# A change to a kernel

A Trainium2 kernel in raw Bass. Each change is traced through the code before it is run; then its result is given, and at the end why.

## The inputs

The reference program's inputs, by name, type and shape:

~~~text
dense_ctx: float32 [2048, 16]
ids: int32 [2048, 32]
tbl_0: float32 [1000, 64]
tbl_1: float32 [1000, 64]
tbl_2: float32 [1000, 64]
tbl_3: float32 [1250, 64]
tbl_4: float32 [1250, 64]
tbl_5: float32 [1250, 64]
tbl_6: float32 [1250, 64]
tbl_7: float32 [1000, 64]
tbl_8: float32 [12500, 64]
tbl_9: float32 [125000, 64]
tbl_10: float32 [1250, 64]
tbl_11: float32 [1250, 64]
tbl_12: float32 [1000, 64]
tbl_13: float32 [1000, 64]
tbl_14: float32 [12500, 64]
tbl_15: float32 [125000, 64]
tbl_16: float32 [1250, 64]
tbl_17: float32 [125000, 64]
tbl_18: float32 [1250, 64]
tbl_19: float32 [12500, 64]
tbl_20: float32 [1250, 64]
tbl_21: float32 [12500, 64]
tbl_22: float32 [12500, 64]
tbl_23: float32 [1250, 64]
tbl_24: float32 [1000, 64]
tbl_25: float32 [1250, 64]
tbl_26: float32 [1000, 64]
tbl_27: float32 [1250, 64]
tbl_28: float32 [1250, 64]
tbl_29: float32 [12500, 64]
tbl_30: float32 [1250, 64]
tbl_31: float32 [1250, 64]
W_top1: float32 [512, 512]
b_top1: float32 [512]
W_top2: float32 [512, 256]
b_top2: float32 [256]
W_top3: float32 [256, 1]
L0_rec_kernel: float32 [64, 496, 64]
~~~

## The kernel

This version passes the check below.

~~~python
import numpy as np
import concourse.bass as bass
import concourse.mybir as mybir
from contextlib import ExitStack
F32 = mybir.dt.float32
F32R = mybir.dt.float32r
I32 = mybir.dt.int32
ALU = mybir.AluOpType
ACT = mybir.ActivationFunctionType
P = 128
B, FIELDS, D = 2048, 32, 64
DENSE = 16
H1, H2 = 512, 256
CHUNK = 512
CHUNKS = B // CHUNK
TILES = CHUNK // P
IDS_HALF = FIELDS // 2
GROUPS = [(j, k) for j in range(1, FIELDS) for k in range((j + 1) // 2)]
NG = len(GROUPS)
PAIRS = NG // 2
QUADS = NG // 4
BLOCKS = 2 * NG // P
QUADS_PER_BLOCK = QUADS // BLOCKS
FIRST = {j: GROUPS.index((j, 0)) for j in range(1, FIELDS)}
LAST = {j: FIRST[j] + (j + 1) // 2 - 1 for j in range(1, FIELDS)}
K_BLOCK = 1024
K_BLOCKS = NG * P // K_BLOCK
LANDING = 8
PRODUCT_SLOTS = 4
def transpose_before_pair(f):
    return 0 if f <= 2 else FIRST[f - 1] // 2 + 1
def z_row(q):
    return P * (q // 64) + 32 * (q % 4) + 2 * (q % 64 // 4)
def build(nc, ids, dense_t, tables, kern, w1, b1, w2, b2, w3, out):
    z_dram = nc.dram_tensor("z_scratch", [CHUNKS, BLOCKS, P, CHUNK], F32, kind="Internal").ap()
    ctx = ExitStack()
    with ctx:
        def sem(name):
            return ctx.enter_context(nc.semaphore(name))
        def sb(name, shape, dt=F32, on=ctx):
            return on.enter_context(nc.sbuf_tensor(name, shape, dt))
        selector = sb("selector", [P, 62])
        identity = sb("identity", [P, P])
        b1_sb = sb("b1_sb", [P, H1 // P])
        b2_sb = sb("b2_sb", [P, H2 // P])
        w3_sb = sb("w3_sb", [P, H2 // P])
        ids_sb = [sb(f"ids_sb{h}", [P, TILES, IDS_HALF], I32) for h in range(2)]
        pair_phase = ExitStack()
        k_split = sb("k_split", [P, NG * P], F32R, pair_phase)
        xt = sb("xt", [P, FIELDS // 2, CHUNK], F32, pair_phase)
        x_hi = sb("x_hi", [P, 2, CHUNK], F32R, pair_phase)
        x_lo = sb("x_lo", [P, 2, CHUNK], F32R, pair_phase)
        landing = sb("landing", [P, LANDING, TILES, D], F32, pair_phase)
        product = sb("product", [P, PRODUCT_SLOTS, 2, CHUNK], F32, pair_phase)
        k_raw = product[:, 0:2].rearrange("p a b n -> p a (b n)")
        doubled = sb("doubled", [P, 2, TILES, 2, D], F32, pair_phase)
        z_stage = sb("z_stage", [P, CHUNK], F32, pair_phase)
        pair_phase.close()
        mlp_phase = ExitStack()
        w1_sb = sb("w1_sb", [P, H1 // P, H1], F32, mlp_phase)
        w2_sb = sb("w2_sb", [P, H1 // P, H2], F32, mlp_phase)
        z_sb = sb("z_sb", [P, CHUNKS, BLOCKS, CHUNK], F32, mlp_phase)
        h1_sb = sb("h1_sb", [P, 2, H1 // P, CHUNK], F32, mlp_phase)
        h2_sb = sb("h2_sb", [P, CHUNKS, H2 // P, CHUNK], F32, mlp_phase)
        y_sb = sb("y_sb", [P, CHUNK], F32, mlp_phase)
        mlp_phase.close()
        mlp_bytes = 4 * (4 * H1 + 4 * H2 + CHUNKS * BLOCKS * CHUNK + 2 * 4 * CHUNK + CHUNKS * 2 * CHUNK + CHUNK)
        mlp_free_pair = -(-mlp_bytes // (4 * P)) // 2 + 1
        t_ps = ctx.enter_context(nc.psum_tensor("t_ps", [P, 2, 2, CHUNK], F32))
        x_ps = ctx.enter_context(nc.psum_tensor("x_ps", [P, 2, CHUNK], F32))
        z_ps = ctx.enter_context(nc.psum_tensor("z_ps", [P, 2, CHUNK], F32))
        ids_loaded = [sem(f"ids_loaded{h}") for h in range(2)]
        gathered = [sem(f"gathered{s}") for s in range(LANDING)]
        doubles_made = sem("doubles_made")
        transposed = sem("transposed")
        lo_made = sem("lo_made")
        xt_copied = sem("xt_copied")
        t_done = sem("t_done")
        products_done = sem("products_done")
        summed = sem("summed")
        z_copied = sem("z_copied")
        z_stored = sem("z_stored")
        k_loaded = [sem(f"k_loaded{s}") for s in range(2)]
        k_rounded = sem("k_rounded")
        k_split_done = sem("k_split_done")
        fields_started = sem("fields_started")
        identity_zeroed = sem("identity_zeroed")
        selector_zeroed = sem("selector_zeroed")
        constants = sem("constants")
        small_loaded = sem("small_loaded")
        w_loaded = sem("w_loaded")
        z_loaded = [sem(f"z_loaded{c}") for c in range(CHUNKS)]
        dense_loaded = [sem(f"dense_loaded{c}") for c in range(CHUNKS)]
        l1_done = sem("l1_done")
        h1_made = sem("h1_made")
        l2_done = sem("l2_done")
        h2_made = sem("h2_made")
        l3_done = sem("l3_done")
        y_made = sem("y_made")
        y_stored = sem("y_stored")
        block = ctx.enter_context(nc.Block())
        @block.sync
        def _(sp):
            def load_ids(c, h):
                rows = ids[bass.ds(c * CHUNK, CHUNK), h * IDS_HALF:(h + 1) * IDS_HALF]
                sp.dma_start(ids_sb[h][:], rows.rearrange("(t p) f -> p t f", p=P)).then_inc(ids_loaded[h], 16)
            load_ids(0, 0)
            load_ids(0, 1)
            for n in range(K_BLOCKS):
                if n >= 2:
                    sp.wait_ge(k_split_done, n - 1)
                for half in range(2):
                    sp.dma_start(k_raw[half * D:(half + 1) * D, n % 2, :],
                                 kern[:, n * K_BLOCK:(n + 1) * K_BLOCK]).then_inc(k_loaded[n % 2], 16)
            sp.dma_start(b1_sb[:], b1.rearrange("(p m) -> p m", p=P)).then_inc(small_loaded, 16)
            sp.dma_start(b2_sb[:], b2.rearrange("(p m) -> p m", p=P)).then_inc(small_loaded, 16)
            sp.dma_start(w3_sb[:], w3.rearrange("(p m) -> p m", p=P)).then_inc(small_loaded, 16)
            def chunk(c, more):
                for b in range(BLOCKS):
                    sp.wait_ge(z_copied, (c + 1) * BLOCKS + b + 1)
                    sp.dma_start(z_dram[bass.ds(c, 1), b].rearrange("a p n -> (a p) n"), z_stage[:])\
                      .then_inc(z_stored, 16)
                    if more and b == 0:
                        sp.wait_ge(transposed, (c + 1) * FIELDS + IDS_HALF)
                        load_ids(c + 1, 0)
                if more:
                    sp.wait_ge(transposed, (c + 2) * FIELDS)
                    load_ids(c + 1, 1)
            with sp.Fori(0, CHUNKS - 1) as c:
                chunk(c, True)
            chunk(CHUNKS - 1, False)
            sp.wait_ge(y_made, CHUNKS)
            sp.dma_start(out.rearrange("(c n) o -> c (n o)", c=CHUNKS), y_sb[0:97:32, :]).then_inc(y_stored, 16)
            sp.wait_ge(y_stored, 16)
        @block.gpsimd
        def _(pool):
            pool.memset(identity[:], 0.0).then_inc(identity_zeroed, 1)
            pool.wait_ge(identity_zeroed, 1)
            pool.affine_select(out=identity[:], in_=identity[:], compare_op=ALU.not_equal, fill=1.0, base=0,
                               pattern=[[-1, P]], channel_multiplier=1).then_inc(constants, 1)
            with pool.Fori(0, CHUNKS) as c:
                for f in range(FIELDS):
                    h, col = f // IDS_HALF, f % IDS_HALF
                    if col == 0:
                        pool.wait_ge(ids_loaded[h], (c + 1) * 16)
                    pool.wait_ge(doubles_made, (c + 1) * FIELDS + f - LANDING + 1)
                    pool.sem_inc(fields_started, 1)
                    for t in range(TILES):
                        pool.indirect_dma_start(
                            out=landing[:, f % LANDING, t, :], out_offset=None, in_=tables[f][:, :],
                            in_offset=bass.IndirectOffsetOnAxis(ap=ids_sb[h][:, t, col:col + 1], axis=0),
                        ).then_inc(gathered[f % LANDING], 16)
            pool.wait_ge(t_done, CHUNKS * PAIRS + mlp_free_pair)
            pool.dma_start(w1_sb[:], w1.rearrange("(k p) n -> p k n", p=P)).then_inc(w_loaded, 16)
            pool.dma_start(w2_sb[:], w2.rearrange("(k p) n -> p k n", p=P)).then_inc(w_loaded, 16)
            def load_z(c):
                pool.wait_ge(z_stored, 16 * BLOCKS * (c + 1))
                pool.dma_start(z_sb[:, c], z_dram[c].rearrange("b p n -> p b n")).then_inc(z_loaded[c], 16)
            def load_dense(c):
                pool.wait_ge(z_loaded[c], 16)
                for m in range(DENSE):
                    row = z_row(LAST[2 * m + 1]) + 1
                    pool.dma_start(z_sb[row % P:row % P + 1, c, row // P, :],
                                 dense_t[m:m + 1, c * CHUNK:(c + 1) * CHUNK]).then_inc(dense_loaded[c], 16)
            for c in range(CHUNKS - 1):
                load_z(c)
            for c in range(CHUNKS - 1):
                load_dense(c)
            load_z(CHUNKS - 1)
            load_dense(CHUNKS - 1)
        @block.tensor
        def _(pe):
            pe.sem_inc(transposed, FIELDS)
            pe.sem_inc(t_done, PAIRS)
            pe.sem_inc(summed, QUADS)
            pe.wait_ge(constants, 3)
            def transpose_field(c, f):
                pe.wait_ge(doubles_made, (c + 1) * FIELDS + f + 1)
                pe.wait_ge(xt_copied, (c + 1) * FIELDS + f - 1)
                pe.wait_ge(lo_made, (c + 1) * (FIELDS - 1) + (f - 2 if f >= 2 else f - 1))
                for t in range(TILES):
                    last = pe.transpose(x_ps[:, f % 2, t * P:(t + 1) * P],
                                        doubled[:, f % 2, t].rearrange("p a d -> p (a d)"), identity[:])
                last.then_inc(transposed, 1)
            def contract_pair(c, p):
                pe.wait_ge(products_done, (c + 1) * PAIRS + p - 1)
                for g in range(2):
                    q = 2 * p + g
                    j, k = GROUPS[q]
                    if k == 0:
                        pe.wait_ge(lo_made, (c + 1) * (FIELDS - 1) + j)
                    if q % (K_BLOCK // P) == 0:
                        pe.wait_ge(k_split_done, q // (K_BLOCK // P) + 1)
                    w = k_split[:, q * P:(q + 1) * P]
                    pe.matmul(t_ps[:, p % 2, g, :], w, x_hi[:, j % 2, :], start=True, stop=False)
                    last = pe.matmul(t_ps[:, p % 2, g, :], w, x_lo[:, j % 2, :], start=False, stop=True)
                last.then_inc(t_done, 1)
            def sum_quad(c, Q):
                b, r = Q // QUADS_PER_BLOCK, Q % QUADS_PER_BLOCK
                if r == 0:
                    pe.wait_ge(z_copied, (c + 1) * BLOCKS + b - 1)
                pe.wait_ge(products_done, (c + 1) * PAIRS + 2 * Q + 2)
                for s in range(4):
                    last = pe.matmul(z_ps[32 * s:32 * s + 32, b % 2, :], selector[:, 30 - 2 * r:62 - 2 * r],
                                     product[:, (2 * Q + s // 2) % PRODUCT_SLOTS, s % 2, :],
                                     start=(r == 0), stop=(r == QUADS_PER_BLOCK - 1), skip_group_check=True)
                last.then_inc(summed, 1)
            with pe.Fori(0, CHUNKS) as c:
                for p in range(PAIRS):
                    for f in range(FIELDS):
                        if transpose_before_pair(f) == p:
                            transpose_field(c, f)
                    contract_pair(c, p)
                    if p % 2 and p > 1:
                        sum_quad(c, p // 2 - 1)
                sum_quad(c, QUADS - 1)
            pe.wait_ge(w_loaded, 32)
            pe.wait_ge(small_loaded, 48)
            def layer1(c):
                pe.wait_ge(z_loaded[c], 16)
                pe.wait_ge(dense_loaded[c], 16 * DENSE)
                for m in range(H1 // P):
                    if c:
                        pe.wait_ge(h1_made, (c - 1) * 4 + m + 1)
                    for k in range(BLOCKS):
                        last = pe.matmul(t_ps[:, m // 2, m % 2, :], w1_sb[:, k, m * P:(m + 1) * P],
                                         z_sb[:, c, k, :], start=(k == 0), stop=(k == BLOCKS - 1))
                    last.then_inc(l1_done, 1)
            def layer2(c):
                pe.wait_ge(h1_made, (c + 1) * 4)
                for m in range(H2 // P):
                    if c:
                        pe.wait_ge(h2_made, (c - 1) * 2 + m + 1)
                    for k in range(H1 // P):
                        last = pe.matmul(x_ps[:, m, :], w2_sb[:, k, m * P:(m + 1) * P],
                                         h1_sb[:, c % 2, k, :], start=(k == 0), stop=(k == H1 // P - 1))
                    last.then_inc(l2_done, 1)
            layer1(0)
            for c in range(CHUNKS):
                if c + 1 < CHUNKS:
                    layer1(c + 1)
                layer2(c)
            pe.wait_ge(h2_made, CHUNKS * 2)
            pe.wait_ge(z_copied, (CHUNKS + 1) * BLOCKS)
            for k in range(H2 // P):
                for c in range(CHUNKS):
                    last = pe.matmul(z_ps[32 * c:32 * c + 1, 0, :], w3_sb[:, k:k + 1], h2_sb[:, c, k, :],
                                     start=(k == 0), stop=(k == H2 // P - 1), skip_group_check=True)
            last.then_inc(l3_done, 1)
        @block.scalar
        def _(act):
            act.sem_inc(doubles_made, FIELDS)
            act.sem_inc(xt_copied, FIELDS)
            act.sem_inc(z_copied, BLOCKS)
            for n in range(K_BLOCKS):
                act.wait_ge(k_loaded[n % 2], 32 * (n // 2 + 1))
                act.activation(k_split[:, n * K_BLOCK:(n + 1) * K_BLOCK], k_raw[:, n % 2, :], ACT.Copy)\
                   .then_inc(k_rounded, 1)
            def double_field(c, f):
                act.wait_ge(gathered[f % LANDING], (c * (FIELDS // LANDING) + f // LANDING + 1) * 16 * TILES)
                act.wait_ge(transposed, (c + 1) * FIELDS + f - 1)
                rows = landing[:, f % LANDING].rearrange("p t (a d) -> p t a d", a=1).to_broadcast((P, TILES, 2, D))
                act.activation(doubled[:, f % 2], rows, ACT.Copy).then_inc(doubles_made, 1)
            def take_field(c, f):
                half = slice(D * (f % 2), D * (f % 2) + D)
                act.wait_ge(transposed, (c + 1) * FIELDS + f + 1)
                if f:
                    if f >= 3:
                        act.wait_ge(t_done, (c + 1) * PAIRS + LAST[f - 2] // 2 + 1)
                    else:
                        act.wait_ge(t_done, c * PAIRS + LAST[f + FIELDS - 2 if f == 1 else FIELDS - 2] // 2 + 1)
                    act.activation(x_hi[:, f % 2, :], x_ps[:, f % 2, :], ACT.Copy)
                act.wait_ge(products_done, c * PAIRS + (FIRST[FIELDS - 1] + f // 2) // 2 + 1)
                act.activation(xt[half, f // 2, :], x_ps[half, f % 2, :], ACT.Copy).then_inc(xt_copied, 1)
            def take_block(c, b):
                act.wait_ge(summed, (c + 1) * QUADS + (b + 1) * QUADS_PER_BLOCK)
                if b:
                    act.wait_ge(z_stored, (c * BLOCKS + b) * 16)
                else:
                    act.wait_ge(z_stored, c * BLOCKS * 16)
                act.activation(z_stage[:], z_ps[:, b % 2, :], ACT.Copy).then_inc(z_copied, 1)
            with act.Fori(0, CHUNKS) as c:
                double_field(c, 0)
                double_field(c, 1)
                for p in range(PAIRS):
                    for f in range(FIELDS):
                        if transpose_before_pair(f) == p:
                            take_field(c, f)
                            if f + 2 < FIELDS:
                                double_field(c, f + 2)
                    if p % (2 * QUADS_PER_BLOCK) == 1 and p > 1:
                        take_block(c, p // (2 * QUADS_PER_BLOCK) - 1)
                take_block(c, BLOCKS - 1)
            act.wait_ge(small_loaded, 48)
            def hidden1(c):
                for m in range(H1 // P):
                    act.wait_ge(l1_done, c * 4 + m + 1)
                    if c >= 2 and m == 0:
                        act.wait_ge(l2_done, (c - 1) * 2)
                    act.activation(h1_sb[:, c % 2, m, :], t_ps[:, m // 2, m % 2, :], ACT.Relu,
                                   bias=b1_sb[:, m:m + 1]).then_inc(h1_made, 1)
            def hidden2(c):
                for m in range(H2 // P):
                    act.wait_ge(l2_done, c * 2 + m + 1)
                    act.activation(h2_sb[:, c, m, :], x_ps[:, m, :], ACT.Relu,
                                   bias=b2_sb[:, m:m + 1]).then_inc(h2_made, 1)
            hidden1(0)
            for c in range(CHUNKS):
                if c + 1 < CHUNKS:
                    hidden1(c + 1)
                hidden2(c)
        @block.vector
        def _(dve):
            dve.memset(selector[:], 0.0).then_inc(selector_zeroed, 1)
            dve.wait_ge(selector_zeroed, 1)
            dve.memset(selector[0:D, 30:31], 1.0).then_inc(constants, 1)
            dve.memset(selector[D:P, 31:32], 1.0).then_inc(constants, 1)
            dve.sem_inc(lo_made, FIELDS - 1)
            dve.sem_inc(products_done, PAIRS)
            for n in range(K_BLOCKS):
                dve.wait_ge(k_rounded, n + 1)
                cols = slice(n * K_BLOCK, (n + 1) * K_BLOCK)
                dve.tensor_tensor(k_split[D:P, cols], k_raw[D:P, n % 2, :], k_split[D:P, cols].bitcast(F32),
                                  op=ALU.subtract).then_inc(k_split_done, 1)
            def take_field(c, f):
                dve.wait_ge(xt_copied, (c + 1) * FIELDS + f + 1)
                dve.tensor_tensor(x_lo[:, f % 2, :], x_ps[:, f % 2, :], x_hi[:, f % 2, :].bitcast(F32),
                                  op=ALU.subtract).then_inc(lo_made, 1)
            def multiply_pair(c, p):
                q = 2 * p
                (j, k), (j2, k2) = GROUPS[q], GROUPS[q + 1]
                if k == 0 or k2 == 0:
                    dve.wait_ge(xt_copied, (c + 1) * FIELDS + (j2 if k2 == 0 else j) + 1)
                dve.wait_ge(t_done, (c + 1) * PAIRS + p + 1)
                dve.wait_ge(summed, (c + 1) * QUADS + p // 2 - 1)
                slot = p % PRODUCT_SLOTS
                if j == j2:
                    last = dve.tensor_tensor(product[:, slot], t_ps[:, p % 2], xt[:, k:k + 2, :], op=ALU.mult)
                else:
                    dve.tensor_tensor(product[:, slot, 0], t_ps[:, p % 2, 0], xt[:, k, :], op=ALU.mult)
                    last = dve.tensor_tensor(product[:, slot, 1], t_ps[:, p % 2, 1], xt[:, k2, :], op=ALU.mult)
                last.then_inc(products_done, 1)
            with dve.Fori(0, CHUNKS) as c:
                for p in range(PAIRS):
                    for f in range(1, FIELDS):
                        if transpose_before_pair(f) == p:
                            take_field(c, f)
                    multiply_pair(c, p)
            dve.wait_ge(l3_done, 1)
            for c in range(CHUNKS):
                dve.tensor_copy(y_sb[32 * c:32 * c + 1, :], z_ps[32 * c:32 * c + 1, 0, :]).then_inc(y_made, 1)
def pair_index(i, j):
    return i * (FIELDS - 1) - i * (i - 1) // 2 + (j - i - 1)
def kernel(**inputs):
    import concourse.bacc as bacc
    from concourse.bass_utils import run_bass_kernel_spmd
    k_in = np.asarray(inputs["L0_rec_kernel"])
    kern = np.zeros((D, NG, 2, D), k_in.dtype)
    w1_in = np.asarray(inputs["W_top1"])
    w1 = np.zeros_like(w1_in)
    for q, (j, k) in enumerate(GROUPS):
        for h in range(2):
            row = z_row(q) + h
            if 2 * k + h < j:
                n = pair_index(2 * k + h, j)
                kern[:, q, h] = k_in[:, n]
                w1[row] = w1_in[n]
            else:
                w1[row] = w1_in[FIELDS * (FIELDS - 1) // 2 + k]
    arrays = {
        "ids": np.ascontiguousarray(inputs["ids"]),
        "dense_t": np.ascontiguousarray(np.asarray(inputs["dense_ctx"]).T),
        "kern": kern.reshape(D, NG * P),
        "w1": w1,
        "b1": np.ascontiguousarray(np.asarray(inputs["b_top1"]).reshape(-1, P).T).reshape(-1),
        "w2": np.ascontiguousarray(inputs["W_top2"]),
        "b2": np.ascontiguousarray(np.asarray(inputs["b_top2"]).reshape(-1, P).T).reshape(-1),
        "w3": np.ascontiguousarray(np.asarray(inputs["W_top3"]).reshape(-1, P).T).reshape(-1),
    }
    for f in range(FIELDS):
        arrays[f"tbl_{f}"] = np.ascontiguousarray(inputs[f"tbl_{f}"])
    nc = bacc.Bacc("TRN2", target_bir_lowering=False, num_devices=1)
    ap = {n: nc.dram_tensor(n, a.shape, mybir.dt.from_np(a.dtype), kind="ExternalInput").ap()
          for n, a in arrays.items()}
    out = nc.dram_tensor("y", (B, 1), F32, kind="ExternalOutput").ap()
    build(nc, ap["ids"], ap["dense_t"], [ap[f"tbl_{f}"] for f in range(FIELDS)], ap["kern"],
          ap["w1"], ap["b1"], ap["w2"], ap["b2"], ap["w3"], out)
    r = run_bass_kernel_spmd(nc, [arrays], core_ids=[0])
    return r.results[0]["y"]
~~~

## The check

Each version is built for the chip and then run in the instruction-level simulator with its race detector on. The run must end, and the outputs must be finite and agree with the reference within bounds. A version can fail by a data race, a semaphore race, a deadlock, NaN or inf, wrong values, a read of memory that it has not written, or a refusal by the build. The simulator fills memory that was never written with NaN and refuses most reads of bytes that still belong to an earlier tile.

## Change 1, to the kernel above

~~~diff
--- before.py
+++ after.py
@@ -15,22 +15,67 @@
 CHUNKS = B // CHUNK
 TILES = CHUNK // P
 IDS_HALF = FIELDS // 2
-GROUPS = [(j, k) for j in range(1, FIELDS) for k in range((j + 1) // 2)]
+PREFETCHED = 8
+def groups_in_order():
+    steps = {j: [(j, k) for k in range((j + 1) // 2)] for j in range(1, FIELDS)}
+    low = PREFETCHED // 2
+    order = [g for j in range(1, FIELDS - 2) for g in steps[j]]
+    order += [g for k in range(low) for g in ((FIELDS - 2, k), (FIELDS - 1, k))]
+    return order + steps[FIELDS - 2][low:] + steps[FIELDS - 1][low:]
+GROUPS = groups_in_order()
 NG = len(GROUPS)
-PAIRS = NG // 2
 QUADS = NG // 4
+EARLY = sum((j + 1) // 2 for j in range(1, PREFETCHED)) // 4
+LATE = QUADS - EARLY
 BLOCKS = 2 * NG // P
 QUADS_PER_BLOCK = QUADS // BLOCKS
-FIRST = {j: GROUPS.index((j, 0)) for j in range(1, FIELDS)}
-LAST = {j: FIRST[j] + (j + 1) // 2 - 1 for j in range(1, FIELDS)}
-K_BLOCK = 1024
-K_BLOCKS = NG * P // K_BLOCK
-LANDING = 8
+LATE_QUADS = [(0, q) for q in range(EARLY, QUADS)]
+BODY = LATE_QUADS[:-2] + [(1, 0)] + LATE_QUADS[-2:] + [(1, q) for q in range(1, EARLY)]
+LAST_BODY = LATE_QUADS
+NEXT_FIELDS = {LATE - 7: 0, LATE - 6: 1, LATE - 1: 2, LATE: 3, LATE + 1: 4}
+PREPARED = len(NEXT_FIELDS)
+def first_unit(j):
+    return (GROUPS.index((j, 0)) // 4) - EARLY
+def last_unit(j):
+    return (GROUPS.index((j, (j - 1) // 2)) // 4) - EARLY
+FIELD_UNIT = {m: max(first_unit(2 * m) - 3, last_unit(2 * m - 3) + 1 if m > PREPARED else 0)
+              for m in range(PREPARED, FIELDS // 2)}
+K_COLS = 4 * P
+K_AHEAD = 16
+LANDING = 4
 PRODUCT_SLOTS = 4
-def transpose_before_pair(f):
-    return 0 if f <= 2 else FIRST[f - 1] // 2 + 1
+LO_BEHIND = 1
+X_SLOTS = 4
+def x_slot(f):
+    return f - 1 if f < 4 else f % X_SLOTS
+def x_slot_before(f):
+    order = [g for g in range(f - 1, 0, -1)] + [g for g in range(FIELDS - 1, f - 1, -1)]
+    return next((g, g >= f) for g in order if x_slot(g) == x_slot(f))
 def z_row(q):
     return P * (q // 64) + 32 * (q % 4) + 2 * (q % 64 // 4)
+def quads_before(c, q):
+    if q >= EARLY:
+        body = LAST_BODY if isinstance(c, int) and c == CHUNKS - 1 else BODY
+        return c * QUADS + EARLY + body.index((0, q))
+    if isinstance(c, int) and c == 0:
+        return q
+    return (c - 1) * QUADS + EARLY + BODY.index((1, q))
+def items_before(c, q, item=0):
+    return 2 * quads_before(c, q) + item
+def ring_slot(c, q, item, slots):
+    return items_before(c if isinstance(c, int) else 1, q, item) % slots
+def items_through(c, j, k):
+    g = GROUPS.index((j, k))
+    return items_before(c, g // 4, g % 4 // 2) + 1
+def wait(engine, semaphore, value):
+    if not isinstance(value, int) or value > 0:
+        engine.wait_ge(semaphore, value)
+def run_chunks(engine, first, body, last):
+    first()
+    body(0)
+    with engine.Fori(1, CHUNKS - 1) as c:
+        body(c)
+    last(CHUNKS - 1)
 def build(nc, ids, dense_t, tables, kern, w1, b1, w2, b2, w3, out):
     z_dram = nc.dram_tensor("z_scratch", [CHUNKS, BLOCKS, P, CHUNK], F32, kind="Internal").ap()
     ctx = ExitStack()
@@ -48,12 +93,11 @@
         pair_phase = ExitStack()
         k_split = sb("k_split", [P, NG * P], F32R, pair_phase)
         xt = sb("xt", [P, FIELDS // 2, CHUNK], F32, pair_phase)
-        x_hi = sb("x_hi", [P, 2, CHUNK], F32R, pair_phase)
-        x_lo = sb("x_lo", [P, 2, CHUNK], F32R, pair_phase)
-        landing = sb("landing", [P, LANDING, TILES, D], F32, pair_phase)
+        x_hi = sb("x_hi", [P, X_SLOTS, CHUNK], F32R, pair_phase)
+        x_lo = sb("x_lo", [P, X_SLOTS, CHUNK], F32R, pair_phase)
+        landing = sb("landing", [P, LANDING, TILES, 2, D], F32, pair_phase)
         product = sb("product", [P, PRODUCT_SLOTS, 2, CHUNK], F32, pair_phase)
-        k_raw = product[:, 0:2].rearrange("p a b n -> p a (b n)")
-        doubled = sb("doubled", [P, 2, TILES, 2, D], F32, pair_phase)
+        k_raw = sb("k_raw", [P, 2, K_COLS], F32, pair_phase)
         z_stage = sb("z_stage", [P, CHUNK], F32, pair_phase)
         pair_phase.close()
         mlp_phase = ExitStack()
@@ -65,16 +109,18 @@
         y_sb = sb("y_sb", [P, CHUNK], F32, mlp_phase)
         mlp_phase.close()
         mlp_bytes = 4 * (4 * H1 + 4 * H2 + CHUNKS * BLOCKS * CHUNK + 2 * 4 * CHUNK + CHUNKS * 2 * CHUNK + CHUNK)
-        mlp_free_pair = -(-mlp_bytes // (4 * P)) // 2 + 1
+        mlp_quads = -(-mlp_bytes // (4 * K_COLS))
         t_ps = ctx.enter_context(nc.psum_tensor("t_ps", [P, 2, 2, CHUNK], F32))
         x_ps = ctx.enter_context(nc.psum_tensor("x_ps", [P, 2, CHUNK], F32))
         z_ps = ctx.enter_context(nc.psum_tensor("z_ps", [P, 2, CHUNK], F32))
         ids_loaded = [sem(f"ids_loaded{h}") for h in range(2)]
         gathered = [sem(f"gathered{s}") for s in range(LANDING)]
-        doubles_made = sem("doubles_made")
+        fields_started = sem("fields_started")
         transposed = sem("transposed")
+        xt_copied = sem("xt_copied")
+        hi_made = sem("hi_made")
         lo_made = sem("lo_made")
-        xt_copied = sem("xt_copied")
+        x_ready = sem("x_ready")
         t_done = sem("t_done")
         products_done = sem("products_done")
         summed = sem("summed")
@@ -83,7 +129,6 @@
         k_loaded = [sem(f"k_loaded{s}") for s in range(2)]
         k_rounded = sem("k_rounded")
         k_split_done = sem("k_split_done")
-        fields_started = sem("fields_started")
         identity_zeroed = sem("identity_zeroed")
         selector_zeroed = sem("selector_zeroed")
         constants = sem("constants")
@@ -104,31 +149,40 @@
             def load_ids(c, h):
                 rows = ids[bass.ds(c * CHUNK, CHUNK), h * IDS_HALF:(h + 1) * IDS_HALF]
                 sp.dma_start(ids_sb[h][:], rows.rearrange("(t p) f -> p t f", p=P)).then_inc(ids_loaded[h], 16)
-            load_ids(0, 0)
-            load_ids(0, 1)
-            for n in range(K_BLOCKS):
-                if n >= 2:
-                    sp.wait_ge(k_split_done, n - 1)
+            def load_k(q):
+                wait(sp, k_split_done, q - 1)
                 for half in range(2):
-                    sp.dma_start(k_raw[half * D:(half + 1) * D, n % 2, :],
-                                 kern[:, n * K_BLOCK:(n + 1) * K_BLOCK]).then_inc(k_loaded[n % 2], 16)
-            sp.dma_start(b1_sb[:], b1.rearrange("(p m) -> p m", p=P)).then_inc(small_loaded, 16)
-            sp.dma_start(b2_sb[:], b2.rearrange("(p m) -> p m", p=P)).then_inc(small_loaded, 16)
-            sp.dma_start(w3_sb[:], w3.rearrange("(p m) -> p m", p=P)).then_inc(small_loaded, 16)
-            def chunk(c, more):
+                    sp.dma_start(k_raw[half * D:(half + 1) * D, q % 2, :],
+                                 kern[:, q * K_COLS:(q + 1) * K_COLS]).then_inc(k_loaded[q % 2], 16)
+            def store_block(c, b):
+                sp.wait_ge(z_copied, c * BLOCKS + b + 1)
+                sp.dma_start(z_dram[bass.ds(c, 1), b].rearrange("a p n -> (a p) n"), z_stage[:])\
+                  .then_inc(z_stored, 16)
+            def start():
+                load_ids(0, 0)
+                load_ids(0, 1)
+                for q in range(K_AHEAD):
+                    load_k(q)
+                sp.dma_start(b1_sb[:], b1.rearrange("(p m) -> p m", p=P)).then_inc(small_loaded, 16)
+                sp.dma_start(b2_sb[:], b2.rearrange("(p m) -> p m", p=P)).then_inc(small_loaded, 16)
+                sp.dma_start(w3_sb[:], w3.rearrange("(p m) -> p m", p=P)).then_inc(small_loaded, 16)
+            def body(c):
+                for u in range(LATE):
+                    if isinstance(c, int) and c == 0 and K_AHEAD + u < QUADS:
+                        load_k(K_AHEAD + u)
+                    if (u + EARLY) % QUADS_PER_BLOCK == QUADS_PER_BLOCK - 1:
+                        b = (u + EARLY) // QUADS_PER_BLOCK
+                        store_block(c, b)
+                        if b == 0:
+                            sp.wait_ge(transposed, c * (FIELDS // 2) + IDS_HALF // 2)
+                            load_ids(c + 1, 0)
+                        if b == BLOCKS - 2:
+                            sp.wait_ge(transposed, (c + 1) * (FIELDS // 2))
+                            load_ids(c + 1, 1)
+            def last(c):
                 for b in range(BLOCKS):
-                    sp.wait_ge(z_copied, (c + 1) * BLOCKS + b + 1)
-                    sp.dma_start(z_dram[bass.ds(c, 1), b].rearrange("a p n -> (a p) n"), z_stage[:])\
-                      .then_inc(z_stored, 16)
-                    if more and b == 0:
-                        sp.wait_ge(transposed, (c + 1) * FIELDS + IDS_HALF)
-                        load_ids(c + 1, 0)
-                if more:
-                    sp.wait_ge(transposed, (c + 2) * FIELDS)
-                    load_ids(c + 1, 1)
-            with sp.Fori(0, CHUNKS - 1) as c:
-                chunk(c, True)
-            chunk(CHUNKS - 1, False)
+                    store_block(c, b)
+            run_chunks(sp, start, body, last)
             sp.wait_ge(y_made, CHUNKS)
             sp.dma_start(out.rearrange("(c n) o -> c (n o)", c=CHUNKS), y_sb[0:97:32, :]).then_inc(y_stored, 16)
             sp.wait_ge(y_stored, 16)
@@ -138,19 +192,24 @@
             pool.wait_ge(identity_zeroed, 1)
             pool.affine_select(out=identity[:], in_=identity[:], compare_op=ALU.not_equal, fill=1.0, base=0,
                                pattern=[[-1, P]], channel_multiplier=1).then_inc(constants, 1)
-            with pool.Fori(0, CHUNKS) as c:
-                for f in range(FIELDS):
-                    h, col = f // IDS_HALF, f % IDS_HALF
-                    if col == 0:
+            def gather_chunk(c):
+                for m in range(FIELDS // 2):
+                    h = 2 * m // IDS_HALF
+                    if 2 * m % IDS_HALF == 0:
                         pool.wait_ge(ids_loaded[h], (c + 1) * 16)
-                    pool.wait_ge(doubles_made, (c + 1) * FIELDS + f - LANDING + 1)
+                    wait(pool, transposed, c * (FIELDS // 2) + m - LANDING + 1)
                     pool.sem_inc(fields_started, 1)
-                    for t in range(TILES):
-                        pool.indirect_dma_start(
-                            out=landing[:, f % LANDING, t, :], out_offset=None, in_=tables[f][:, :],
-                            in_offset=bass.IndirectOffsetOnAxis(ap=ids_sb[h][:, t, col:col + 1], axis=0),
-                        ).then_inc(gathered[f % LANDING], 16)
-            pool.wait_ge(t_done, CHUNKS * PAIRS + mlp_free_pair)
+                    for a in range(2):
+                        col = (2 * m + a) % IDS_HALF
+                        for t in range(TILES):
+                            pool.indirect_dma_start(
+                                out=landing[:, m % LANDING, t, a, :], out_offset=None, in_=tables[2 * m + a][:, :],
+                                in_offset=bass.IndirectOffsetOnAxis(ap=ids_sb[h][:, t, col:col + 1], axis=0),
+                            ).then_inc(gathered[m % LANDING], 16)
+            gather_chunk(0)
+            with pool.Fori(1, CHUNKS) as c:
+                gather_chunk(c)
+            pool.wait_ge(t_done, items_before(CHUNKS - 1, mlp_quads, 1) + 1)
             pool.dma_start(w1_sb[:], w1.rearrange("(k p) n -> p k n", p=P)).then_inc(w_loaded, 16)
             pool.dma_start(w2_sb[:], w2.rearrange("(k p) n -> p k n", p=P)).then_inc(w_loaded, 16)
             def load_z(c):
@@ -159,9 +218,9 @@
             def load_dense(c):
                 pool.wait_ge(z_loaded[c], 16)
                 for m in range(DENSE):
-                    row = z_row(LAST[2 * m + 1]) + 1
+                    row = z_row(GROUPS.index((2 * m + 1, m))) + 1
                     pool.dma_start(z_sb[row % P:row % P + 1, c, row // P, :],
-                                 dense_t[m:m + 1, c * CHUNK:(c + 1) * CHUNK]).then_inc(dense_loaded[c], 16)
+                                   dense_t[m:m + 1, c * CHUNK:(c + 1) * CHUNK]).then_inc(dense_loaded[c], 16)
             for c in range(CHUNKS - 1):
                 load_z(c)
             for c in range(CHUNKS - 1):
@@ -170,50 +229,63 @@
             load_dense(CHUNKS - 1)
         @block.tensor
         def _(pe):
-            pe.sem_inc(transposed, FIELDS)
-            pe.sem_inc(t_done, PAIRS)
-            pe.sem_inc(summed, QUADS)
             pe.wait_ge(constants, 3)
-            def transpose_field(c, f):
-                pe.wait_ge(doubles_made, (c + 1) * FIELDS + f + 1)
-                pe.wait_ge(xt_copied, (c + 1) * FIELDS + f - 1)
-                pe.wait_ge(lo_made, (c + 1) * (FIELDS - 1) + (f - 2 if f >= 2 else f - 1))
+            def transpose_fields(c, m):
+                pe.wait_ge(gathered[m % LANDING], (c * (FIELDS // 2 // LANDING) + m // LANDING + 1) * 16 * 2 * TILES)
+                wait(pe, hi_made, c * (FIELDS - 1) + (2 * m - 3 if m >= 2 else 2 * m - 2))
                 for t in range(TILES):
-                    last = pe.transpose(x_ps[:, f % 2, t * P:(t + 1) * P],
-                                        doubled[:, f % 2, t].rearrange("p a d -> p (a d)"), identity[:])
+                    last = pe.transpose(x_ps[:, m % 2, t * P:(t + 1) * P],
+                                        landing[:, m % LANDING, t].rearrange("p a d -> p (a d)"), identity[:])
                 last.then_inc(transposed, 1)
-            def contract_pair(c, p):
-                pe.wait_ge(products_done, (c + 1) * PAIRS + p - 1)
+            def contract_item(c, q, item):
+                before = items_before(c, q, item)
+                wait(pe, products_done, before - 1)
+                if isinstance(c, int) and c == 0 and item == 0:
+                    pe.wait_ge(k_split_done, q + 1)
+                slot = ring_slot(c, q, item, 2)
                 for g in range(2):
-                    q = 2 * p + g
-                    j, k = GROUPS[q]
+                    n = 4 * q + 2 * item + g
+                    j, k = GROUPS[n]
                     if k == 0:
-                        pe.wait_ge(lo_made, (c + 1) * (FIELDS - 1) + j)
-                    if q % (K_BLOCK // P) == 0:
-                        pe.wait_ge(k_split_done, q // (K_BLOCK // P) + 1)
-                    w = k_split[:, q * P:(q + 1) * P]
-                    pe.matmul(t_ps[:, p % 2, g, :], w, x_hi[:, j % 2, :], start=True, stop=False)
-                    last = pe.matmul(t_ps[:, p % 2, g, :], w, x_lo[:, j % 2, :], start=False, stop=True)
+                        pe.wait_ge(x_ready, c * (FIELDS - 1) + j)
+                    w = k_split[:, n * P:(n + 1) * P]
+                    pe.matmul(t_ps[:, slot, g, :], w, x_hi[:, x_slot(j), :], start=True, stop=False)
+                    last = pe.matmul(t_ps[:, slot, g, :], w, x_lo[:, x_slot(j), :], start=False, stop=True)
                 last.then_inc(t_done, 1)
-            def sum_quad(c, Q):
-                b, r = Q // QUADS_PER_BLOCK, Q % QUADS_PER_BLOCK
+            def sum_quad(c, q):
+                b, r = q // QUADS_PER_BLOCK, q % QUADS_PER_BLOCK
                 if r == 0:
-                    pe.wait_ge(z_copied, (c + 1) * BLOCKS + b - 1)
-                pe.wait_ge(products_done, (c + 1) * PAIRS + 2 * Q + 2)
+                    wait(pe, z_copied, c * BLOCKS + b - 1)
+                pe.wait_ge(products_done, items_before(c, q) + 2)
                 for s in range(4):
                     last = pe.matmul(z_ps[32 * s:32 * s + 32, b % 2, :], selector[:, 30 - 2 * r:62 - 2 * r],
-                                     product[:, (2 * Q + s // 2) % PRODUCT_SLOTS, s % 2, :],
+                                     product[:, ring_slot(c, q, s // 2, PRODUCT_SLOTS), s % 2, :],
                                      start=(r == 0), stop=(r == QUADS_PER_BLOCK - 1), skip_group_check=True)
                 last.then_inc(summed, 1)
-            with pe.Fori(0, CHUNKS) as c:
-                for p in range(PAIRS):
-                    for f in range(FIELDS):
-                        if transpose_before_pair(f) == p:
-                            transpose_field(c, f)
-                    contract_pair(c, p)
-                    if p % 2 and p > 1:
-                        sum_quad(c, p // 2 - 1)
-                sum_quad(c, QUADS - 1)
+            def start():
+                transpose_fields(0, 0)
+                transpose_fields(0, 1)
+                for q in range(EARLY):
+                    if q + 2 < PREPARED:
+                        transpose_fields(0, q + 2)
+                    contract_item(0, q, 0)
+                    contract_item(0, q, 1)
+                    if q:
+                        sum_quad(0, q - 1)
+            def body(c, quads=BODY):
+                behind = (c, EARLY - 1)
+                for u, (dc, q) in enumerate(quads):
+                    for m in (m for m in FIELD_UNIT if FIELD_UNIT[m] == u):
+                        transpose_fields(c, m)
+                    if quads is BODY and u in NEXT_FIELDS:
+                        transpose_fields(c + 1, NEXT_FIELDS[u])
+                    contract_item(c + dc, q, 0)
+                    contract_item(c + dc, q, 1)
+                    sum_quad(*behind)
+                    behind = (c + dc, q)
+                if quads is LAST_BODY:
+                    sum_quad(*behind)
+            run_chunks(pe, start, body, lambda c: body(c, LAST_BODY))
             pe.wait_ge(w_loaded, 32)
             pe.wait_ge(small_loaded, 48)
             def layer1(c):
@@ -241,7 +313,7 @@
                     layer1(c + 1)
                 layer2(c)
             pe.wait_ge(h2_made, CHUNKS * 2)
-            pe.wait_ge(z_copied, (CHUNKS + 1) * BLOCKS)
+            pe.wait_ge(z_copied, CHUNKS * BLOCKS)
             for k in range(H2 // P):
                 for c in range(CHUNKS):
                     last = pe.matmul(z_ps[32 * c:32 * c + 1, 0, :], w3_sb[:, k:k + 1], h2_sb[:, c, k, :],
@@ -249,48 +321,53 @@
             last.then_inc(l3_done, 1)
         @block.scalar
         def _(act):
-            act.sem_inc(doubles_made, FIELDS)
-            act.sem_inc(xt_copied, FIELDS)
-            act.sem_inc(z_copied, BLOCKS)
-            for n in range(K_BLOCKS):
-                act.wait_ge(k_loaded[n % 2], 32 * (n // 2 + 1))
-                act.activation(k_split[:, n * K_BLOCK:(n + 1) * K_BLOCK], k_raw[:, n % 2, :], ACT.Copy)\
+            def round_k(q):
+                act.wait_ge(k_loaded[q % 2], 32 * (q // 2 + 1))
+                act.activation(k_split[:, q * K_COLS:(q + 1) * K_COLS], k_raw[:, q % 2, :], ACT.Copy)\
                    .then_inc(k_rounded, 1)
-            def double_field(c, f):
-                act.wait_ge(gathered[f % LANDING], (c * (FIELDS // LANDING) + f // LANDING + 1) * 16 * TILES)
-                act.wait_ge(transposed, (c + 1) * FIELDS + f - 1)
-                rows = landing[:, f % LANDING].rearrange("p t (a d) -> p t a d", a=1).to_broadcast((P, TILES, 2, D))
-                act.activation(doubled[:, f % 2], rows, ACT.Copy).then_inc(doubles_made, 1)
-            def take_field(c, f):
-                half = slice(D * (f % 2), D * (f % 2) + D)
-                act.wait_ge(transposed, (c + 1) * FIELDS + f + 1)
-                if f:
-                    if f >= 3:
-                        act.wait_ge(t_done, (c + 1) * PAIRS + LAST[f - 2] // 2 + 1)
-                    else:
-                        act.wait_ge(t_done, c * PAIRS + LAST[f + FIELDS - 2 if f == 1 else FIELDS - 2] // 2 + 1)
-                    act.activation(x_hi[:, f % 2, :], x_ps[:, f % 2, :], ACT.Copy)
-                act.wait_ge(products_done, c * PAIRS + (FIRST[FIELDS - 1] + f // 2) // 2 + 1)
-                act.activation(xt[half, f // 2, :], x_ps[half, f % 2, :], ACT.Copy).then_inc(xt_copied, 1)
+            def take_fields(c, m):
+                act.wait_ge(transposed, c * (FIELDS // 2) + m + 1)
+                if not (isinstance(c, int) and c == 0):
+                    act.wait_ge(products_done, items_through(c - 1, FIELDS - 1, m))
+                act.activation(xt[:, m, :], x_ps[:, m % 2, :], ACT.Copy).then_inc(xt_copied, 1)
+                fields = [f for f in (2 * m, 2 * m + 1) if f]
+                for f in fields:
+                    g, earlier = x_slot_before(f)
+                    if not earlier:
+                        act.wait_ge(t_done, items_through(c, g, (g - 1) // 2))
+                    elif not (isinstance(c, int) and c == 0):
+                        act.wait_ge(t_done, items_through(c - 1, g, (g - 1) // 2))
+                    own = slice(D * (f % 2), D * (f % 2) + D)
+                    act.activation(x_hi[0:D, x_slot(f), :], x_ps[own, m % 2, :], ACT.Copy)
+                    act.activation(x_hi[D:P, x_slot(f), :], x_ps[own, m % 2, :], ACT.Copy).then_inc(hi_made, 1)
+                for f in fields:
+                    act.wait_ge(lo_made, c * (FIELDS - 1) + f)
+                    own = slice(D * (f % 2), D * (f % 2) + D)
+                    other = slice(D - D * (f % 2), P - D * (f % 2))
+                    act.activation(x_lo[other, x_slot(f), :], x_lo[own, x_slot(f), :].bitcast(F32), ACT.Copy)\
+                       .then_inc(x_ready, 1)
             def take_block(c, b):
-                act.wait_ge(summed, (c + 1) * QUADS + (b + 1) * QUADS_PER_BLOCK)
-                if b:
-                    act.wait_ge(z_stored, (c * BLOCKS + b) * 16)
-                else:
-                    act.wait_ge(z_stored, c * BLOCKS * 16)
+                act.wait_ge(summed, quads_before(c, (b + 1) * QUADS_PER_BLOCK - 1) + 1)
+                wait(act, z_stored, (c * BLOCKS + b) * 16)
                 act.activation(z_stage[:], z_ps[:, b % 2, :], ACT.Copy).then_inc(z_copied, 1)
-            with act.Fori(0, CHUNKS) as c:
-                double_field(c, 0)
-                double_field(c, 1)
-                for p in range(PAIRS):
-                    for f in range(FIELDS):
-                        if transpose_before_pair(f) == p:
-                            take_field(c, f)
-                            if f + 2 < FIELDS:
-                                double_field(c, f + 2)
-                    if p % (2 * QUADS_PER_BLOCK) == 1 and p > 1:
-                        take_block(c, p // (2 * QUADS_PER_BLOCK) - 1)
-                take_block(c, BLOCKS - 1)
+            def start():
+                for q in range(K_AHEAD):
+                    round_k(q)
+                for m in range(PREPARED):
+                    take_fields(0, m)
+            def body(c, quads=BODY):
+                for u, (dc, q) in enumerate(quads):
+                    if isinstance(c, int) and c == 0 and K_AHEAD + u < QUADS:
+                        round_k(K_AHEAD + u)
+                    for m in (m for m in FIELD_UNIT if FIELD_UNIT[m] == u):
+                        take_fields(c, m)
+                    if quads is BODY and u in NEXT_FIELDS:
+                        take_fields(c + 1, NEXT_FIELDS[u])
+                    if u and quads[u - 1][0] == 0 and quads[u - 1][1] % QUADS_PER_BLOCK == QUADS_PER_BLOCK - 1:
+                        take_block(c, quads[u - 1][1] // QUADS_PER_BLOCK)
+                if quads is LAST_BODY:
+                    take_block(c, BLOCKS - 1)
+            run_chunks(act, start, body, lambda c: body(c, LAST_BODY))
             act.wait_ge(small_loaded, 48)
             def hidden1(c):
                 for m in range(H1 // P):
@@ -315,37 +392,52 @@
             dve.wait_ge(selector_zeroed, 1)
             dve.memset(selector[0:D, 30:31], 1.0).then_inc(constants, 1)
             dve.memset(selector[D:P, 31:32], 1.0).then_inc(constants, 1)
-            dve.sem_inc(lo_made, FIELDS - 1)
-            dve.sem_inc(products_done, PAIRS)
-            for n in range(K_BLOCKS):
-                dve.wait_ge(k_rounded, n + 1)
-                cols = slice(n * K_BLOCK, (n + 1) * K_BLOCK)
-                dve.tensor_tensor(k_split[D:P, cols], k_raw[D:P, n % 2, :], k_split[D:P, cols].bitcast(F32),
+            def split_k(q):
+                dve.wait_ge(k_rounded, q + 1)
+                cols = slice(q * K_COLS, (q + 1) * K_COLS)
+                dve.tensor_tensor(k_split[D:P, cols], k_raw[D:P, q % 2, :], k_split[D:P, cols].bitcast(F32),
                                   op=ALU.subtract).then_inc(k_split_done, 1)
             def take_field(c, f):
-                dve.wait_ge(xt_copied, (c + 1) * FIELDS + f + 1)
-                dve.tensor_tensor(x_lo[:, f % 2, :], x_ps[:, f % 2, :], x_hi[:, f % 2, :].bitcast(F32),
-                                  op=ALU.subtract).then_inc(lo_made, 1)
-            def multiply_pair(c, p):
-                q = 2 * p
-                (j, k), (j2, k2) = GROUPS[q], GROUPS[q + 1]
+                if f:
+                    own = slice(D * (f % 2), D * (f % 2) + D)
+                    dve.wait_ge(hi_made, c * (FIELDS - 1) + f)
+                    dve.tensor_tensor(x_lo[own, x_slot(f), :], xt[own, f // 2, :],
+                                      x_hi[own, x_slot(f), :].bitcast(F32), op=ALU.subtract).then_inc(lo_made, 1)
+            def multiply_item(c, q, item):
+                (j, k), (j2, k2) = GROUPS[4 * q + 2 * item], GROUPS[4 * q + 2 * item + 1]
                 if k == 0 or k2 == 0:
-                    dve.wait_ge(xt_copied, (c + 1) * FIELDS + (j2 if k2 == 0 else j) + 1)
-                dve.wait_ge(t_done, (c + 1) * PAIRS + p + 1)
-                dve.wait_ge(summed, (c + 1) * QUADS + p // 2 - 1)
-                slot = p % PRODUCT_SLOTS
-                if j == j2:
-                    last = dve.tensor_tensor(product[:, slot], t_ps[:, p % 2], xt[:, k:k + 2, :], op=ALU.mult)
+                    dve.wait_ge(xt_copied, c * (FIELDS // 2) + max(j, j2) // 2 + 1)
+                dve.wait_ge(t_done, items_before(c, q, item) + 1)
+                wait(dve, summed, quads_before(c, q) - 1)
+                t_slot, slot = ring_slot(c, q, item, 2), ring_slot(c, q, item, PRODUCT_SLOTS)
+                if k2 == k + 1:
+                    last = dve.tensor_tensor(product[:, slot], t_ps[:, t_slot], xt[:, k:k + 2, :], op=ALU.mult)
                 else:
-                    dve.tensor_tensor(product[:, slot, 0], t_ps[:, p % 2, 0], xt[:, k, :], op=ALU.mult)
-                    last = dve.tensor_tensor(product[:, slot, 1], t_ps[:, p % 2, 1], xt[:, k2, :], op=ALU.mult)
+                    dve.tensor_tensor(product[:, slot, 0], t_ps[:, t_slot, 0], xt[:, k, :], op=ALU.mult)
+                    last = dve.tensor_tensor(product[:, slot, 1], t_ps[:, t_slot, 1], xt[:, k2, :], op=ALU.mult)
                 last.then_inc(products_done, 1)
-            with dve.Fori(0, CHUNKS) as c:
-                for p in range(PAIRS):
-                    for f in range(1, FIELDS):
-                        if transpose_before_pair(f) == p:
-                            take_field(c, f)
-                    multiply_pair(c, p)
+            def start():
+                for q in range(K_AHEAD):
+                    split_k(q)
+                for f in range(4):
+                    take_field(0, f)
+                for q in range(EARLY):
+                    multiply_item(0, q, 0)
+                    multiply_item(0, q, 1)
+                    if q + 2 < PREPARED:
+                        take_field(0, 2 * q + 4)
+                        take_field(0, 2 * q + 5)
+            def body(c, quads=BODY):
+                for u, (dc, q) in enumerate(quads):
+                    if isinstance(c, int) and c == 0 and K_AHEAD + u < QUADS:
+                        split_k(K_AHEAD + u)
+                    for item in range(2):
+                        for m in (m for m in FIELD_UNIT if FIELD_UNIT[m] == u - LO_BEHIND):
+                            take_field(c, 2 * m + item)
+                        if quads is BODY and u - LO_BEHIND in NEXT_FIELDS:
+                            take_field(c + 1, 2 * NEXT_FIELDS[u - LO_BEHIND] + item)
+                        multiply_item(c + dc, q, item)
+            run_chunks(dve, start, body, lambda c: body(c, LAST_BODY))
             dve.wait_ge(l3_done, 1)
             for c in range(CHUNKS):
                 dve.tensor_copy(y_sb[32 * c:32 * c + 1, :], z_ps[32 * c:32 * c + 1, 0, :]).then_inc(y_made, 1)
~~~

### Trace

1. The diff in order.
- Constants: `GROUPS` is reordered. `EARLY`, `LATE`, `BODY`, `LAST_BODY`, `NEXT_FIELDS`, `FIELD_UNIT`, `LO_BEHIND` and four x slots are new, as are the helpers for counts and slots.
- SBUF: `x_hi`/`x_lo` get 4 slots, `landing` takes field pairs, `k_raw` is its own buffer, `doubled` goes.
- Semaphores: `hi_made` and `x_ready` are new, `doubles_made` goes, and the initial `sem_inc` offsets go.
- sync: kernel weights come per quad, 16 ahead and the rest inside `body(0)`. The id reloads move.
- gpsimd: gathers are per field pair and wait on `transposed`. The MLP load threshold moves.
- tensor: `transpose_fields`, `contract_item`, `sum_quad`, peeled start/body/last.
- scalar: `round_k`, `take_fields` (xt, x_hi, the other half of x_lo), `take_block`.
- vector: `split_k`, `take_field` (own half of x_lo), `multiply_item`.

2. Constants. NG = 2(1+…+15)+16 = 256 and QUADS = 64. EARLY = (1+1+2+2+3+3+4)/4 = 4, LATE = 60, 16 quads per block. `BODY` is quads 4..61 at units 0..57, (1,0) at 58, 62 and 63 at 59 and 60, then (1,1..3): 64 units. `NEXT_FIELDS` = {53:0, 54:1, 59:2, 60:3, 61:4} and PREPARED = 5. `FIELD_UNIT`: for m=5, first group (10,0) is index 25, quad 6, unit 2, so max(-1, 0) = 0. For m=6, max(2, 3) = 3. For m=15, 49.

3. Space. The pair phase per partition is 131072 + 32768 + 8192 + 8192 + 8192 + 16384 + 4096 + 2048 = 210944 bytes. The constants and ids are 248 + 512 + 16 + 8 + 8 + 512 = 1304. The total of 212248 is below the usable space of about 212,800 bytes (about 208 KiB), about 550 bytes spare, and small padding still fits.

4. Do the new operands break an engine rule? `x_hi[0:D]` from `x_ps[own]` is a ScalarE read of PSUM and a write of SBUF, which the Trainium skill's PSUM page permits. In the vector `take_field`, `xt[own]` and `x_hi[own]` start on the same partition, 0 or 64, so the two-quadrant hang does not arise. The multiplies take one PSUM input. These hold.

5. Startup order. ACT rounds quads 0..15 and DVE splits 0..15; sync's `wait(sp, k_split_done, q - 1)` keeps two `k_raw` slots safe. PE transposes m=0 and 1. ACT takes m=0, making `hi_made` 1, then waits `lo_made` 1, which DVE's `take_field(0, 1)` gives. For m=1, fields 2 and 3 go to slots 1 and 2 and `lo_made` reaches 3. PE's quad 0 needs `x_ready` 3, which holds. DVE multiplies quad 0, then takes fields 4 and 5; field 4 reuses slot 0 of field 1, and ACT waits for `t_done` of (1,0). Quads 1 to 3 follow, with DVE taking 6, 7 and then 8, 9. Field 9 reuses slot 1 of field 5, last used by (5,2), index 8, quad 2 item 0, which PE has reached. So the start ends with `lo_made` = 9 and no cycle.

6. Are x_ps banks safe there? `transpose_fields` waits `hi_made` for 2m-3, the last field of pair m-2, whose ACT reads come in order after the xt copy. DVE no longer reads x_ps. Closed by that wait.

7. Unit 0 of `body(0)`. ACT runs `round_k(16)`, making `k_rounded` 17. Then FIELD_UNIT[5] == 0 sends it to `take_fields(0, 5)`: copy to xt, x_hi for fields 10 and 11, then `act.wait_ge(lo_made, c * (FIELDS - 1) + f)` with f = 10. `lo_made` is 9, so ACT holds there. DVE at unit 0 runs `split_k(16)`, which needs `k_rounded` 17 and passes. Its field loop looks for FIELD_UNIT == u - LO_BEHIND = -1 and finds nothing. It multiplies quad 4.

8. Does DVE reach field 10 next? At unit 1 the first statement is `if isinstance(c, int) and c == 0 and K_AHEAD + u < QUADS: split_k(K_AHEAD + u)`, that is `split_k(17)`. It begins `dve.wait_ge(k_rounded, q + 1)`, needing 18. `take_field(0, 10)` comes after it on the same queue.

9. Who raises `k_rounded` to 18? Only `round_k(17)`, at ACT's unit 1, after `take_fields(0, 5)`. That call waits for `lo_made` 10, which only DVE's `take_field(0, 10)` can give. ACT waits for DVE and DVE waits for ACT. Neither count has another source: `k_rounded` is incremented only in `round_k` and `lo_made` only in `take_field`, and the old initial `sem_inc` of `lo_made` is gone. No timing helps, since both queues execute in program order and the wait values are fixed. The ring is complete. PE proceeds a little and stops at `products_done` or `x_ready` 10.

10. The remaining places. At units 54 and 55, would a second cycle exist? DVE at unit 55 runs `take_field(c + 1, 3)` before `multiply_item(c, 59, 1)`. Field 3 has slot 2, and `x_slot_before(3)` is field 30, so ACT waits for `t_done` through (30,14), index 243, quad 60 item 1. PE's (60,1) waits `products_done` of all but the item before it, thus (59,1), which DVE has not issued. That is another closed ring, later.

11. Other checks. `z_copied` at `c * BLOCKS + b - 1` frees the bank of block b-2. In `multiply_item`, the test `k2 == k + 1` also meets (31,0),(30,1), where xt rows 0 and 1 are the right ones. An xt row is rewritten after the products of (31,m), which follow (30,m). The ring slots agree between chunks because 128 items is a multiple of 4. None of these precedes unit 1 with a fault.

12. Weighing. The first fault met, on every schedule, is the ring at unit 1 of chunk 0: `split_k(17)` against `take_fields(0, 5)`. No unordered access was found before it, and the new operands look buildable. The forecast is that the run stops with ScalarE on `lo_made` and VectorE on `k_rounded`, a deadlock; the ring at unit 55 would stop it in any case.

Verdict before the run: it deadlocks (chance of passing: 3 in 100).

### Result

The version deadlocked.

~~~text
DeadlockException: Deadlock detected!
simulate(): machine quiescent with 19 timeline(s) still parked — deadlock:
  core 0 I-113: parked on SemWait { wait: SyncWait { sync_type: semaphore, id: 120, ant_name: Some("k_split_done"), wait_mode: sem_ge_imm, wait_value: Some(18), wait_reg: None }, receive_overhead_ns: 0 }
  core 0 I-1430: parked on SemWait { wait: SyncWait { sync_type: semaphore, id: 113, ant_name: Some("products_done"), wait_mode: sem_ge_imm, wait_value: Some(11), wait_reg: None }, receive_overhead_ns: 12 }
  core 0 I-5511: parked on SemWait { wait: SyncWait { sync_type: semaphore, id: 110, ant_name: Some("lo_made"), wait_mode: sem_ge_imm, wait_value: Some(10), wait_reg: None }, receive_overhead_ns: 8 }
[cut]
~~~

## Trying a fix

Step 9 found it: ScalarE's `lo_made` 10 is `take_fields(0, 5)`, against `split_k(17)`. The sync queue's `k_split_done` 18 is `load_k(19)`, TensorE's `products_done` 11 quad 6: both follow. The patch delays splits by `LO_BEHIND` and also opens step 10's ring and two sync-queue rings.

~~~diff
--- before.py
+++ after.py
@@ -33,5 +33,5 @@
 BODY = LATE_QUADS[:-2] + [(1, 0)] + LATE_QUADS[-2:] + [(1, q) for q in range(1, EARLY)]
 LAST_BODY = LATE_QUADS
-NEXT_FIELDS = {LATE - 7: 0, LATE - 6: 1, LATE - 1: 2, LATE: 3, LATE + 1: 4}
+NEXT_FIELDS = {LATE - 7: 0, LATE - 4: 1, LATE - 1: 2, LATE: 3, LATE + 1: 4}
 PREPARED = len(NEXT_FIELDS)
 def first_unit(j):
@@ -162,5 +162,5 @@
                 load_ids(0, 0)
                 load_ids(0, 1)
-                for q in range(K_AHEAD):
+                for q in range(K_AHEAD + 1):
                     load_k(q)
                 sp.dma_start(b1_sb[:], b1.rearrange("(p m) -> p m", p=P)).then_inc(small_loaded, 16)
@@ -169,6 +169,6 @@
             def body(c):
                 for u in range(LATE):
-                    if isinstance(c, int) and c == 0 and K_AHEAD + u < QUADS:
-                        load_k(K_AHEAD + u)
+                    if isinstance(c, int) and c == 0 and K_AHEAD + 1 + u < QUADS:
+                        load_k(K_AHEAD + 1 + u)
                     if (u + EARLY) % QUADS_PER_BLOCK == QUADS_PER_BLOCK - 1:
                         b = (u + EARLY) // QUADS_PER_BLOCK
@@ -177,5 +177,5 @@
                             sp.wait_ge(transposed, c * (FIELDS // 2) + IDS_HALF // 2)
                             load_ids(c + 1, 0)
-                        if b == BLOCKS - 2:
+                        if b == BLOCKS - 1:
                             sp.wait_ge(transposed, (c + 1) * (FIELDS // 2))
                             load_ids(c + 1, 1)
@@ -430,6 +430,6 @@
             def body(c, quads=BODY):
                 for u, (dc, q) in enumerate(quads):
-                    if isinstance(c, int) and c == 0 and K_AHEAD + u < QUADS:
-                        split_k(K_AHEAD + u)
+                    if isinstance(c, int) and c == 0 and LO_BEHIND <= u < LO_BEHIND + QUADS - K_AHEAD:
+                        split_k(K_AHEAD + u - LO_BEHIND)
                     for item in range(2):
                         for m in (m for m in FIELD_UNIT if FIELD_UNIT[m] == u - LO_BEHIND):
~~~

`split_k(16)` at unit 1 needs only rounding ScalarE has finished. Pair 1 at unit 56 finds (30,14) reachable. `load_k(28)` now precedes the store that needs ScalarE's unit 12, and the second id reload, which needs TensorE's unit 49, no longer precedes `load_k(60)`. Splits end at unit 48, before quad 63 at unit 60; no buffer grows. The remaining risk is a further hidden ring or a race in the later chunks; a pass is likelier than not. Chance of passing: 83 in 100.

The patched version passed the check.

The pass confirms that the five hunks together remove the rings; none was tested alone, and the patched version was not run on a chip. It cures the fault: in these rings no producer now stands behind the wait that needs it. The order changes as follows: weight loads on the sync queue come one unit earlier (`load_k(16)` in `start`), splits in `body(0)` come one unit later, pair 1 of the next chunk is prepared two units later, and the second id reload follows block 3's store instead of block 2's.

## Why change 1 failed

The deciding rule is in the code: each queue runs in order and its wait values are fixed, so a wait whose only producer stands behind it through another queue never ends. The Trainium skill's page on hangs lists unsatisfiable semaphore waits as a cause, so a chip would hang too. Before change 1, all weights were loaded, rounded and split ahead of the chunk loop, so no such ring could pass through them.

The trace in hindsight. Steps 7 to 9 decided it, and they hold. Step 9 left open where TensorE would stop; the message shows that it was `products_done`.

The second ring, in step 10, recounts: (30,14) has index 243, quad 60, item 1, and needs (59,1) multiplied first. In the patched version pair 1 is transposed at unit 56 and VectorE takes field 3 at unit 57, after that multiply.

The trace did not examine sync's loop in `body`. By the code, its store at u = 11 waits for ScalarE's `take_block(0, 0)` at unit 12, behind `round_k(28)`, whose load stood after that store. The same holds at u = 27 and 43. The wait for `transposed` 16 also stood before later weight loads. These would be met before unit 55 once the first ring is removed (not run separately).

To carry over. When statements that several engines share are moved, as when start-up work is spread into a loop, list each engine's statements unit by unit and check that none waits on a count whose only producer stands, directly or through other queues, behind that wait or a later statement of the same engine. Do this for the DMA-issuing queue as well.
